# A change to a kernel

A Trainium2 kernel in raw Bass. Each change is traced through the code before it is run; then its result is given, and at the end why.

## The inputs

From the reference program:

~~~python
kernel_name = 'mk_prb_d1_jaxref_r8_616b84'
~~~

The reference program's inputs, by name, type and shape:

~~~text
L0_attn_x: float32 [4, 512, 128]
L0_attn_w_qkv: float32 [384, 128]
L0_attn_w_proj: float32 [128, 128]
L0_attn_b_proj: float32 [128]
L0_attn_rel_bias_table: float32 [32, 16]
L0_ffn_q_nw: float32 [255, 128]
L0_ffn_q_nb: float32 [255]
L0_ffn_q_w1: float32 [256, 128, 16]
L0_ffn_q_b1: float32 [256, 16]
L0_ffn_q_w2: float32 [256, 16, 128]
L0_ffn_q_b2: float32 [256, 128]
L0_ffn_k_nw: float32 [255, 128]
L0_ffn_k_nb: float32 [255]
L0_ffn_k_w1: float32 [256, 128, 16]
L0_ffn_k_b1: float32 [256, 16]
L0_ffn_k_w2: float32 [256, 16, 128]
L0_ffn_k_b2: float32 [256, 128]
L0_ffn_v_nw: float32 [255, 128]
L0_ffn_v_nb: float32 [255]
L0_ffn_v_w1: float32 [256, 128, 16]
L0_ffn_v_b1: float32 [256, 16]
L0_ffn_v_w2: float32 [256, 16, 128]
L0_ffn_v_b2: float32 [256, 128]
L0_ffn_f_nw: float32 [255, 128]
L0_ffn_f_nb: float32 [255]
L0_ffn_f_w1: float32 [256, 128, 16]
L0_ffn_f_b1: float32 [256, 16]
L0_ffn_f_w2: float32 [256, 16, 128]
L0_ffn_f_b2: float32 [256, 128]
~~~

## The kernel

This version passes the check below. Parts that the changes do not touch are left out, as marked.

~~~python
from contextlib import ExitStack
import concourse.bass as bass
from concourse import mybir
F32 = mybir.dt.float32
F32R = mybir.dt.float32r
BF16 = mybir.dt.bfloat16
I32 = mybir.dt.int32
ALU = mybir.AluOpType
ACT = mybir.ActivationFunctionType
X = mybir.AxisListType.X
P = 128
NB, NS = 4, 512
KT = NS // P
NT = NB * KT
H, D = 16, 8
HG = 4
HR = P // HG
NG = H // HG
# ... lines 19 to 21 left out
STRIP = 2 * NS - P
LEAVES, LW, NODES = 256, 16, 256
LB = P // LW
BLK = LEAVES // LB
TILES = NT + BLK
GT = 4
LOGIT_BANKS = (2, 3, 4, 5, 6, 7, 0, 1)
GROUPS = TILES // GT
GPS = GROUPS // NG
NTREE = 3
TF = 3
ROW = P + 1
WROW = 2 * P + 1
U = HG * KT
LAG = 4
SLOTS = U + LAG
WEIGH_AT = 5
STAGES = [(0, "x0"), (2, "h0"), (4, "m0"), (5, "x1"), (6, "y0"), (8, "h1"), (10, "m1"), (11, "x2"), (12, "y1"),
# ... lines 40 to 46 stand in the diff
FG = 6
F_PE = "x0 x1 h0 m0 x2 h1 m1 x3 y0 h2 m2 x4 y1 h3 m3 x5 y2 h4 m4 y3 h5 m5 y4 y5".split()
F_DVE = "x0 x1 x2 m0 x3 m1 y0 x4 m2 y1 x5 m3 y2 m4 y3 m5 y4 y5".split()
QK_AT = (1, 3, 5, 7, 9, 11, 13, 15)
ATT_TILES, ATT_FROM = (0, 5, 5, 6), (0, 2, 2, 0)
# ... lines 52 to 56 left out
def window(kt):
    return max(0, P * kt - SAT), min(NS, P * kt + P + SAT)
# ... lines 59 to 63 left out
def build(nc, x, wq, wk, wv, wp, bp, table, onehot, cf, cb, nw, nb, wl, b2, out):
    bias_hi = nc.dram_tensor("bias_hi", [H, 2 * NS], F32).ap()
    bias_lo = nc.dram_tensor("bias_lo", [H, 2 * NS], F32).ap()
    bias_bf = nc.dram_tensor("bias_bf", [H, 2 * NS], BF16).ap()
    xs = [nc.dram_tensor(f"xs{t}", [TILES * P, ROW], F32).ap() for t in range(2)]
    ys = [nc.dram_tensor(f"ys{t}", [TILES * P, P], F32).ap() for t in range(NTREE)]
    ctx = ExitStack()
    with ctx:
        def sb(name, shape, dt=F32):
            return ctx.enter_context(nc.sbuf_tensor(name, shape, dt))
        xnT = sb("xnT", [P, NB * NS])
        u_hi = sb("u_hi", [P, H, WIN], F32R)
        u_lo = sb("u_lo", [P, H, WIN], F32R)
        strip = sb("strip", [P, H, STRIP], BF16)
        qs = sb("qs", [P, 2, NS], F32R)
        km = sb("km", [P, 2, HG, NS], F32R)
        ks = sb("ks", [P, NS])
        pt = sb("pt", [P, 2, HG, NS])
        osb = sb("osb", [P, NS])
        v_all = sb("v_all", [P, NT, P])
        v_aug = sb("v_aug", [P, 2, KT, HG, HR])
        b_pT = sb("b_pT", [P, NS])
        mx = sb("mx", [P, KT, P])
        att = sb("att", [P, KT, P])
        attT = sb("attT", [P, NS])
        acc = sb("acc", [P, NT, P])
        wq_s = sb("wq_s", [P, NG, P])
        wk_s = sb("wk_s", [P, NG, P])
        wv_s = sb("wv_s", [P, P])
        wp_s = sb("wp_s", [P, P])
        rc = sb("rc", [P, KT, HG])
        far = sb("far", [P, 2, H])
        cst = sb("cst", [P, C_N])
        rev_r = sb("rev_r", [P, P], F32R)
        cbt = sb("cbt", [P, 2, P], BF16)
        xr = sb("xr", [P, NT, ROW])
        yt = sb("yt", [P, NTREE, NT, P])
        xl = sb("xl", [P, 2, GT, ROW])
        wt = sb("wt", [P, 2, GT, WROW])
        xTs = sb("xTs", [P, GT, P])
        hr = sb("hr", [P, GT, P])
        hm = sb("hm", [P, GT, P])
        yl = sb("yl", [P, GT, P])
        slot = sb("slot", [P, NTREE + 1, NT], I32)
        leaf = sb("leaf", [P, NTREE + 1, NT], I32)
# ... lines 109 to 115 stand in the diff
        end = strip[:].rearrange("p a b -> p (a b)").bitcast(F32)
        tok = lambda a: a.rearrange("p (t c) -> p t c", c=P)
        f_hi = km[0:H, 0, 0:2].rearrange("p a b -> p (a b)")
        f_lo = km[0:H, 0, 2:4].rearrange("p a b -> p (a b)")
        f_bf = attT[0:H, :].bitcast(BF16)
        bpb = att[:, 0, :]
        tab_s = osb[0:BUCKETS, 0:H]
        qT = [flat(t[:]) for t in (xTs, hr, hm, yl)]
        kT = wt[:].rearrange("p a b c -> p (a b c)")
        b_ex = [xl[:].rearrange("p a b c -> p (a b c)")[:, i * NS:(i + 1) * NS] for i in range(2)]
        f_wt = end[:, 0:FG * GT * WROW].rearrange("p (q t c) -> p q t c", q=FG, c=WROW)
        f_xl = yt[:].rearrange("p a b c -> p (a b c)")[:, 0:FG * GT * ROW].rearrange("p (q t c) -> p q t c", q=FG, c=ROW)
        f_xTs, f_hr, f_hm, f_yl = (tuple(pt[:, k // 2, k % 2 * 2 + i].rearrange("p (t c) -> p t c", c=P)
                                         for i in range(2)) for k in range(4))
        ps = ctx.enter_context(nc.psum_tensor("ps", [P, 8, NS], F32))
        OB, WB = 4, 6
        BB = {"x": 5, "h": 5, "m": 7, "y": 7}
        TB = lambda g: BB["m"] if g == NG - 1 else WB
# ... lines 134 to 140 stand in the diff
            "fx0 fx1 fx2 fx3 fx4 fx5 fw0 fw1 fw2 fw3 fw4 fw5 f_st0 f_st1 f_x f_xs f_h f_hr f_m f_hm f_y f_yl "
            "g_y g_b g_o0 g_o1 g_o2 g_o3 t_ps t_sb s_ps s_mx s_ex pT_ps pT_sb o_ps y_sb y_add dv d_out").split()}
        LX, LW_ = (S["lx0"], S["lx1"]), (S["lw0"], S["lw1"])
        FX, FW = ([S[f"{n}{q}"] for q in range(FG)] for n in ("fx", "fw"))
        FST = [S["f_st0"], S["f_st1"]]
        block = ctx.enter_context(nc.Block())
        def f_weights(eng, m, q, tiles):
            for k in tiles:
                e = eng.value_load(ew[0:1, bass.ds(m * GT + (TF * TILES + k), 1)], min_val=0, max_val=4 * BLK - 1)
                eng.dma_start(f_wt[:, q, k, :], wl[bass.ds(e, 1), :, :].rearrange("a p c -> p (a c)")).then_inc(FW[q], 16)
        @block.sync
        def _(sp):
            for n, k in CREDIT.items():
                sp.sem_inc(S[n], k)
            sp.dma_start(acc[:], x.rearrange("b (t p) c -> p (b t) c", p=P)).then_inc(S["d_x"], 16)
            sp.dma_start(cst[:], cf).then_inc(S["d_c"], 16)
            sp.dma_start(cbt[:], cb).then_inc(S["d_c"], 16)
            for i, t in enumerate((xTs, hr)):
                sp.dma_start(flat(t[0:BUCKETS]), onehot[:, i * NS:(i + 1) * NS]).then_inc(S["d_f"], 16)
            sp.dma_start(tab_s, table).then_inc(S["d_f"], 16)
            sp.dma_start(bpb, bass.AP(tensor=bp.tensor, offset=0, ap=[[0, P], [1, P]])).then_inc(S["d_w"], 16)
            for dst, src in ((wv_s, wv), (wp_s, wp), (wq_s, wq), (wk_s, wk)):
                sp.dma_start(dst[:], src).then_inc(S["d_w"], 16)
            for i, bucket in enumerate((BUCKETS // 2 - 1, BUCKETS - 1)):
                sp.dma_start(far[:, i, :], bass.AP(tensor=table.tensor, offset=bucket * H, ap=[[0, P], [1, H]])
                             ).then_inc(S["d_w"], 16)
            sp.wait_ge(S["z_mx"], 1)
            n = 3
            zeros = flat(mx[:])[:, 0:n * ROW].unsqueeze(1).to_broadcast([P, TILES // n, n * ROW])
            for t in range(2):
                sp.dma_start(xs[t].rearrange("(p a r) c -> p a (r c)", p=P, r=n),
                             zeros).then_inc(S["d_z"], 16)
            sp.wait_ge(S["tab_sb"], 3)
            sp.dma_start(bias_hi, f_hi.bitcast(F32)).then_inc(S["d_b"], 16)
            sp.dma_start(bias_lo, f_lo.bitcast(F32)).then_inc(S["d_b"], 16)
            sp.dma_start(bias_bf, f_bf).then_inc(S["d_b"], 16)
            sp.wait_ge(S["ln_out"], 4)
            sp.dma_start(t3[:, 0:3 * NODES].rearrange("p (a n) -> p a n", n=NODES), nw[:, 0:3, :]).then_inc(S["d_n"], 16)
            sp.dma_start(t3[:, 3 * NODES:6 * NODES].rearrange("p (a n) -> p a n", n=NODES),
                         bass.AP(tensor=nb.tensor, offset=0, ap=[[0, P], [NODES, 3], [1, NODES]])).then_inc(S["d_n"], 16)
            sp.wait_ge(S["d_b"], 48)
            for dst, tab in ((u_hi, bias_hi), (u_lo, bias_lo)):
                sp.dma_start(dst[:].bitcast(F32), bass.AP(tensor=tab.tensor, offset=NS - P - SAT,
                                                          ap=[[1, P], [2 * NS, H], [1, WIN]])).then_inc(S["d_u"], 16)
            sp.dma_start(strip[:], bass.AP(tensor=bias_bf.tensor, offset=0,
                                           ap=[[1, P], [2 * NS, H], [1, STRIP]])).then_inc(S["d_u"], 16)
# ... lines 187 to 189 left out
            def blocks(n):
                return [sp.value_load(ew[0:1, bass.ds(n * GT + k, 1)], min_val=0, max_val=4 * BLK - 1) for k in range(GT)]
# ... lines 192 to 203 left out
                             ).then_inc(S["st"], 16)
            def tree(t, following):
                n0 = t * GROUPS
                with sp.Fori(0, GROUPS // 2 - 1) as i:
                    for par in range(2):
# ... lines 209 to 222 stand in the diff
                weights(blocks(par), par)
            for t in range(NTREE):
                tree(t, t + 1 < NTREE)
            sp.wait_ge(S["max"], U * NB * NG + CREDIT["max"])
# ... lines 227 to 233 stand in the diff
            for q in range(FG):
                f_rows(q, q)
            def f_store(m, q):
                sp.wait_ge(S["f_yl"], m + 1 + CREDIT["f_yl"])
                sp.dma_start(ys[0][bass.ds(m * GT * P, GT * P), :].rearrange("(t p) c -> p t c", p=P), f_yl[q % 2]
# ... lines 239 to 249 left out
            for b in range(NB):
                sp.wait_ge(S[f"g_o{b}"], 16 * KT)
                sp.dma_start(out[b].rearrange("(t p) c -> p t c", p=P), acc[:, b * KT:(b + 1) * KT, :]).then_inc(S["d_out"], 16)
            sp.wait_ge(S["d_out"], 16 * NB)
        @block.gpsimd
        def _(pool):
            pool.memset(flat(mx[:]), 0.0).then_inc(S["z_mx"], 1)
            pool.memset(xr[:, :, P:ROW], 0.0).then_inc(S["ones"], 1)
            pool.memset(v_aug[:].rearrange("p a b c d -> p (a b c d)"), 1.0).then_inc(S["ones"], 1)
            def scatter(t):
# ... lines 260 to 262 left out
                for k in range(NT):
                    pool.indirect_dma_start(out=xs[t % 2][:, :], out_offset=bass.IndirectOffsetOnAxis(ap=slot[:, t, k:k + 1], axis=0),
                                            in_=xr[:, k, :], in_offset=None).then_inc(S["d_sc"], 16)
                pool.wait_ge(S["d_sc"], 16 * NT * (t + 1))
# ... lines 267 to 271 left out
                    fetch(yt[:, t, k, :], b2, leaf[:, t, k:k + 1], ALU.bypass, S["g_b"])
            def gather(t):
                pool.wait_ge(S["g_b"], 16 * NT * (t + 1))
                pool.wait_ge(S["st"], 16 * GROUPS * (t + 1) + CREDIT["st"])
# ... lines 276 to 281 stand in the diff
            pool.wait_ge(S["id"], NTREE)
            gather_b2(0)
            gather_b2(1)
            scatter(2)
# ... lines 286 to 291 stand in the diff
                fetch(acc[:, k, :], b2, leaf[:, TF, k:k + 1], ALU.add, S["g_b"])
            pool.wait_ge(S["g_b"], 16 * NT * (TF + 1))
            for q in range(2):
                pool.wait_ge(FST[q], 16 * (GROUPS // 2) + CREDIT["f_st0"])
            for k in range(NT):
                fetch(acc[:, k, :], ys[0], slot[:, TF, k:k + 1], ALU.add, S[f"g_o{k // KT}"])
        @block.vector
        def _(dve):
            V = nc.vector
            count = [0]
            def then(ins):
                count[0] += 1
                ins.then_inc(S["dv"], 1)
                dve.wait_ge(S["dv"], count[0])
            col = lambda c, n=1: cst[:, c:c + n]
            lg_bank = lambda k: bank(k).rearrange("p (t n) -> p t n", n=NODES)
            HT = NT // 2
            def norm(src, k, diff):
                for half in (slice(0, HT), slice(HT, NT)):
                    then(V.tensor_reduce(st[:, k, half], src[:, half, :], X, ALU.add))
# ... lines 312 to 318 stand in the diff
                dve.wait_ge(S["rt_out"], nth)
                then(V.reciprocal(r, st[:, 5, :]))
                then(V.tensor_tensor(e, r, r, ALU.mult))
                then(V.tensor_tensor(e, e, v, ALU.mult))
                then(V.tensor_scalar(e, e, -0.5, 1.5, ALU.mult, ALU.add))
                then(V.tensor_tensor(v, r, e, ALU.mult))
            dve.wait_ge(S["d_x"], 16)
            norm(acc[:], 0, tok(t1))
            V.tensor_scalar(st[:, 1, :], st[:, 1, :], 1.0 / P, EPS_LN, ALU.mult, ALU.add).then_inc(S["rt_in"], 1)
            inverse_root(1, 1)
            dve.sem_inc(S["ln_r"], 1)
# ... lines 330 to 335 stand in the diff
            dve.wait_ge(S["rt_out"], 2)
            then(V.tensor_scalar(st[:, 6, :], st[:, 5, :], 1e-18, None, ALU.max))
            then(V.reciprocal(st[:, 6, :], st[:, 6, :]))
            then(V.tensor_tensor(st[:, 6, :], st[:, 6, :], st[:, 3, :], ALU.mult))
            then(V.tensor_tensor(st[:, 6, :], st[:, 6, :], st[:, 5, :], ALU.add))
            V.tensor_scalar(st[:, 3, :], st[:, 6, :], 0.5, EPS_SD, ALU.mult, ALU.add).then_inc(S["rt_in"], 1)
            inverse_root(3, 3)
            dve.sem_inc(S["ln_r"], 1)
# ... lines 344 to 361 stand in the diff
                part = lambda a, n: wb[:, a * NT:(a + n) * NT].rearrange("p (t n) -> p t n", n=n)
                for nth, k in enumerate(LOGIT_BANKS):
                    dve.wait_ge(S["lg"], 8 * t + nth + 1)
                    V.tensor_tensor(bits[:, 2 * k:2 * k + 2, :], lg_bank(k), nbv.unsqueeze(1).to_broadcast([P, 2, NODES]),
# ... lines 366 to 368 left out
                for lv in range(5):
                    n = 1 << lv
                    nxt = part(at, 2 * n).rearrange("p t (j two) -> p t j two", two=2)
                    b = bits[:, :, n - 1:2 * n - 1]
                    if lv == 0:
                        V.tensor_scalar(nxt[:, :, :, 0], b, -1.0, 1.0, ALU.mult, ALU.add)
                        then(V.tensor_copy(nxt[:, :, :, 1], b))
                    else:
                        then(V.tensor_tensor(nxt[:, :, :, 1], here, b, ALU.mult))
                        then(V.tensor_tensor(nxt[:, :, :, 0], here, nxt[:, :, :, 1], ALU.subtract))
# ... lines 379 to 381 left out
                for n, nm in ((64, 2.0), (32, 4.0)):
                    kids = low.rearrange("p t (j two) -> p t j two", two=2)
                    dif, nxt = part(at, n), part(at + n, n)
                    then(V.tensor_tensor(dif, kids[:, :, :, 1], kids[:, :, :, 0], ALU.subtract))
                    then(V.scalar_tensor_tensor(dif, dif, nm, bits[:, :, n - 1:2 * n - 1], ALU.add, ALU.mult))
                    then(V.tensor_tensor(nxt, dif, kids[:, :, :, 0], ALU.add))
                    low, at = nxt, at + 2 * n
                then(V.tensor_tensor(low, low, col(C_B8, BLK).unsqueeze(1).to_broadcast([P, NT, BLK]), ALU.add))
                then(V.tensor_tensor(low, low, here, ALU.mult))
                then(V.tensor_reduce(st[:, 4, :], low, X, ALU.add))
                then(V.tensor_scalar(leaf[:, t, :], st[:, 4, :], float(LEAVES * t), None, ALU.add))
                then(V.tensor_scalar(whole[:, 0:NT], leaf[:, t, :], LB - 1, None, ALU.bitwise_and))
                dve.wait_ge(S["rk"], t + 1)
                c = lambda i, n=BLK: sm[:, i, 0:n]
                then(V.tensor_scalar(whole[:, NT:NT + BLK], ps[:, 1, 0:BLK], float(P - 1), None, ALU.add))
                then(V.tensor_scalar(whole[:, NT:NT + BLK], whole[:, NT:NT + BLK], -P, None, ALU.bitwise_and))
                then(V.tensor_copy(c(0), whole[:, NT:NT + BLK]))
                V.memset(c(2), 1.0)
                then(V.memset(c(3), 0.0))
                then(V.tensor_tensor_scan(c(3), c(2), c(0), 0.0, ALU.mult, ALU.add))
                then(V.tensor_tensor(c(1), c(3), c(0), ALU.subtract))
                rows = work[:, 32 * NT:64 * NT].rearrange("p (t n) -> p t n", n=BLK)
                V.tensor_tensor(rows, bank(0).rearrange("p (t n) -> p t n", n=BLK),
                                c(1).unsqueeze(1).to_broadcast([P, NT, BLK]), ALU.add).then_inc(S["rt"], 1)
                dve.wait_ge(S["rt"], t + 1)
                then(V.tensor_tensor(rows, rows, here, ALU.mult))
                then(V.tensor_reduce(st[:, 5, :], rows, X, ALU.add))
                V.tensor_copy(slot[:, t, :], st[:, 5, :])
# ... lines 410 to 421 stand in the diff
            nbs = t3[:, 3 * NODES:6 * NODES]
            then(V.tensor_scalar(nbs, nbs, -1.0, None, ALU.mult))
            dve.wait_ge(S["xT_sb"], 4)
            for t in range(NTREE):
                route(t, nbs[:, t * NODES:(t + 1) * NODES], bits_a, t1)
            def split_q(n, par):
                dve.wait_ge(S["h"], 2 * n + 2)
                V.scalar_tensor_tensor(qs[:, par], qs[:, par].bitcast(F32), col(C_LQ), bank(PJ[0]), ALU.mult, ALU.add
                                       ).then_inc(S["qs"], 1)
            def split_k(n, par):
                dve.wait_ge(S["h"], 2 * n + 1)
                dve.wait_ge(S["km"], HG * n + 1)
                V.scalar_tensor_tensor(ks[:], ks[:], col(C_LK), bank(PJ[1]), ALU.mult, ALU.add).then_inc(S["ks"], 1)
                dve.wait_ge(S["ks"], n + 1 + CREDIT["ks"])
                for j in range(HG):
                    V.tensor_scalar(km[:, par, j], ks[:], col(C_HEAD + j), col(C_ONE + j), ALU.mult, ALU.add
                                    ).then_inc(S["km"], 1)
            def row_max(n, g, u):
                qt, j = divmod(u, HG)
                dve.wait_ge(S["p1"], U * n + u + 1)
                dve.sem_inc(S["tick"], 1)
                b0 = P * qt
                V.tensor_tensor_reduce(out=bank(u % 2), in0=bank(u % 2), in1=strip[:, HG * g + j, b0:b0 + NS],
                                       scale=1.0, scalar=LOWEST, op0=ALU.add, op1=ALU.max,
                                       accum_out=mx[:, qt, HR * j + 24:HR * j + 25]).then_inc(S["max"], 1)
            def sub_max(n, par):
                dve.wait_ge(S["mt"], n + 1)
                V.tensor_tensor(qs[:, par], qs[:, par].bitcast(F32), bank(WB), ALU.subtract).then_inc(S["qs2"], 1)
            def normalise(n, b, g):
# ... lines 451 to 453 left out
                o = bank(TB(g)).rearrange("p (t j r) -> p t j r", t=KT, r=HR)
# ... lines 455 to 457 left out
                V.tensor_tensor(a, o[:, :, :, 0:D], rc[:].unsqueeze(3).to_broadcast([P, KT, HG, D]), ALU.mult
                                ).then_inc(S["norm"], 1)
            def add_out(b):
                dve.wait_ge(S["pr"], b + 1 + CREDIT["pr"])
                a = acc[:, bass.ds(b * KT, KT), :]
                V.tensor_tensor(a, a, bank(TB(NG - 1)).rearrange("p (t c) -> p t c", c=P), ALU.add).then_inc(S["acc"], 1)
            def stage(k, n):
                if k == "m":
# ... lines 466 to 468 left out
                    V.scalar_tensor_tensor(flat(hm[:]), bank(BB[k]), col(C_LEAF), flat(hr[:]), ALU.is_equal, ALU.mult
                                           ).then_inc(S["hm"], 1)
                elif k == "y":
                    dve.wait_ge(S["yy"], n + 1 + CREDIT["yy"])
                    dve.wait_ge(S["st"], 16 * n + CREDIT["st"])
                    V.tensor_copy(flat(yl[:]), bank(BB[k])).then_inc(S["yl"], 1)
            def attention(k, i):
                if k == "s":
                    dve.wait_ge(S["s_ps"], i + 1)
                    V.tensor_reduce(st[:, 6, i:i + 1], bank(BB["x"]), X, ALU.max, negate=True).then_inc(S["s_mx"], 1)
                else:
                    dve.wait_ge(S["o_ps"], i + 1)
                    then(V.reciprocal(st[:, 7, i:i + 1], st[:, 5, i:i + 1]))
                    V.scalar_tensor_tensor(xr[:, i, 0:P], ps[:, BB["m"], 0:P], st[:, 7, i:i + 1], xr[:, i, 0:P],
                                           ALU.mult, ALU.add).then_inc(S["y_sb"], 1)
            def step(b, g, nxt, tree):
                n = b * NG + g
# ... lines 486 to 500 left out
                if g == NG - 1:
# ... lines 502 to 505 left out
            dve.wait_ge(S["d_u"], 48)
            split_k(0, 0)
            split_q(0, 0)
            dve.wait_ge(S["d_z"], 32)
            for u in range(U):
                row_max(0, 0, u)
            sub_max(0, 0)
            with dve.Fori(0, NTREE) as b:
                for g in range(NG):
# ... lines 515 to 523 stand in the diff
            bits_f = end[:, 1024:3072].bitcast(BF16).rearrange("p (t n) -> p t n", n=NODES)
            route(TF, nbf, bits_f, end[:, 3072:5120])
            with dve.Fori(0, GROUPS // FG) as i:
                for what in F_DVE:
                    q = int(what[1])
                    m, par = i * FG + q, q % 2
                    if what[0] == "x":
                        dve.wait_ge(S["f_x"], m + 1)
                        dve.wait_ge(S["f_h"], m - 1 + CREDIT["f_h"])
                        V.tensor_copy(flat(f_xTs[par]), bank(par)).then_inc(S["f_xs"], 1)
                    elif what[0] == "m":
# ... lines 535 to 537 left out
                        V.scalar_tensor_tensor(flat(f_hm[par]), bank(4 + par), col(C_LEAF), flat(f_hr[par]), ALU.is_equal, ALU.mult
                                               ).then_inc(S["f_hm"], 1)
                    else:
                        dve.wait_ge(S["f_y"], m + 1 + CREDIT["f_y"])
                        dve.wait_ge(FST[par], i * (16 * FG // 2) + (16 * (q // 2) + CREDIT["f_st0"]))
                        V.tensor_copy(flat(f_yl[par]), bank(6 + par)).then_inc(S["f_yl"], 1)
        @block.scalar
        def _(act):
            A = nc.scalar
            def root(nth, k):
                act.wait_ge(S["rt_in"], nth)
                A.activation(st[:, 5, :], st[:, k, :], ACT.Sqrt).then_inc(S["rt_out"], 1)
            for k, (src, diff, dst) in enumerate(((acc, tok(t1), tok(t1)), (tok(t1), tok(t3), xr))):
                for i in range(NT):
                    if i % (NT // 2) == 0:
                        act.wait_ge(S["ln_m"], 2 * k + i // (NT // 2) + 1)
                    last = A.activation(tok(t2)[:, i], src[:, i], ACT.Square, bias=st[:, 2 * k, i:i + 1],
                                        accum_out=st[:, 2 * k + 1, i:i + 1])
                last.then_inc(S["ln_sq"], 1)
# ... lines 557 to 562 left out
                act.wait_ge(S["ln_sub"], k + 1)
                for i in range(NT // 2, NT):
                    last = A.activation(dst[:, i, 0:P], diff[:, i], ACT.Copy, scale=st[:, 2 * k + 1, i:i + 1])
                last.then_inc(S["ln_out"], 1)
            for k in range(4):
                act.wait_ge(S["xT_ps"], k + 1)
                A.activation(xnT[:, k * NS:(k + 1) * NS], bank(k), ACT.Copy).then_inc(S["xT_sb"], 1)
            for k in range(4):
                act.wait_ge(S["v_ps"], k + 1)
                A.activation(flat(v_all[:, 4 * k:4 * k + 4, :]), bank(k), ACT.Copy).then_inc(S["v_sb"], 1)
# ... lines 573 to 578 stand in the diff
                    act.wait_ge(S["p2"], U * n + 1)
                    A.activation(qs[:, par], bank(PJ[0]), ACT.Copy).then_inc(S["h"], 1)
                else:
                    act.wait_ge(S["km"], HG * n + 1)
                    A.activation(ks[:].bitcast(F32R), bank(PJ[1]), ACT.Copy).then_inc(S["h"], 1)
            def values(n, b, g, par):
                act.wait_ge(S["pv"], KT * n + 4)
                A.activation(v_aug[:, par, :, :, 0:D],
                             v_all[:, bass.ds(b * KT, KT), g * HG * D:(g + 1) * HG * D].rearrange("p t (j d) -> p t j d", d=D),
                             ACT.Copy).then_inc(S["vr"], 1)
            def exps(n, g, u):
                kt, j = divmod(u, HG)
                act.wait_ge(S["p2"], U * n + u + 1 + CREDIT["p2"])
                act.wait_ge(S["pv"], KT * n + kt - 1 + CREDIT["pv"])
                lo, hi = window(kt)
                cuts = [(a, b_, c) for a, b_, c in ((0, lo, far[:, 1, HG * g + j:HG * g + j + 1]), (lo, hi, 0.0),
                                                    (hi, NS, far[:, 0, HG * g + j:HG * g + j + 1])) if b_ > a]
                for a, b_, c in cuts:
                    last = A.activation(pt[:, kt % 2, j, a:b_], ps[:, 2 + u % 2, a:b_], ACT.Exp, bias=c)
                last.then_inc(S["ex"], 1)
            def stage(k, n, par):
                if k == "x":
                    act.wait_ge(S["xT"], n + 1)
                    act.wait_ge(S["hh"], n + CREDIT["hh"])
                    A.activation(flat(xTs[:]), bank(BB[k]), ACT.Copy).then_inc(S["xTs"], 1)
                elif k == "h":
                    act.wait_ge(S["hh"], n + 1 + CREDIT["hh"])
                    act.wait_ge(S["hm"], n + CREDIT["hm"])
                    for i in range(GT):
                        last = A.activation(hr[:, i, :], ps[:, BB[k], i * P:(i + 1) * P], ACT.Relu, bias=wt[:, par, i, 2 * P:WROW])
                    last.then_inc(S["hr"], 1)
            def qk_out(t):
                act.wait_ge(S["t_ps"], t + 1)
                if t == 0:
                    act.wait_ge(S["st"], 16 * NTREE * GROUPS + CREDIT["st"])
                b_ = t // 2
                A.activation(kT[:, b_ * NS:(b_ + 1) * NS] if t % 2 else qT[b_], bank(BB["xm"[t % 2]]), ACT.Copy,
                             scale=1.0 if t % 2 else float(P) ** -0.5).then_inc(S["t_sb"], 1)
            def attention(k, i):
                if k == "s":
# ... lines 619 to 621 left out
                    A.activation(b_ex[i % 2], bank(BB["x"]), ACT.Exp, bias=st[:, 6, i:i + 1], accum_out=st[:, 5, i:i + 1]
                                 ).then_inc(S["s_ex"], 1)
                else:
# ... lines 625 to 627 left out
                    A.activation(b_pT[:], bank(BB["m"]), ACT.Copy).then_inc(S["pT_sb"], 1)
            def step(b, g, nxt, tree):
                n = b * NG + g
                if nxt and g > 0:
                    high(n + 1, 1, 1 - g % 2)
                for slot_ in range(SLOTS):
                    if slot_ < U:
# ... lines 635 to 644 left out
                        qk_out(QK_AT.index(slot_))
                act.wait_ge(S["pv"], KT * n + KT + CREDIT["pv"])
                act.wait_ge(S["ot"], n + CREDIT["ot"])
                A.activation(osb[:], bank(OB), ACT.Copy).then_inc(S["osb"], 1)
                if g == NG - 1:
# ... lines 650 to 655 stand in the diff
            act.wait_ge(S["ones"], 2)
            high(0, 1, 0)
            high(0, 0, 0)
            values(0, 0, 0, 0)
            act.wait_ge(S["d_b"], 48)
            act.wait_ge(S["wsc"], 3)
            high(1, 1, 1)
            high(1, 0, 1)
            with act.Fori(0, NTREE) as b:
                for g in range(NG):
# ... lines 666 to 674 stand in the diff
                act.wait_ge(S["f_hm"], m - 1 + CREDIT["f_hm"])
                for k in range(GT):
                    last = A.activation(f_hr[q % 2][:, k, :], ps[:, 2 + q % 2, k * P:(k + 1) * P], ACT.Gelu,
                                        bias=f_wt[:, q, k, 2 * P:WROW])
                last.then_inc(S["f_hr"], 1)
# ... lines 680 to 686 stand in the diff
                for q in range(FG):
                    f_hidden(i, q)
                    if q >= 2:
                        f_next(i, q - 2)
                for q in range(FG - 2, FG):
# ... lines 692 to 695 left out
        def _(pe):
            T = nc.tensor
            ident = cst[:, C_ID:C_ID + P]
            quarter = lambda b_, k: ps[:, b_, k * P:(k + 1) * P]
            pe.wait_ge(S["d_f"], 48)
            for i, t in enumerate((xTs, hr)):
# ... lines 702 to 708 stand in the diff
                    for i in range(4):
                        last = T.transpose(quarter(b0 + k, i), src(4 * k + i), ident)
                    last.then_inc(S[done], 1)
            pe.wait_ge(S["ln_out"], 2)
            transposes(lambda i: tok(t1)[:, i, :], 0, "xT_ps")
            pe.wait_ge(S["d_w"], 16 * 7)
            pe.wait_ge(S["xT_sb"], 4)
            for k in range(4):
# ... lines 717 to 722 stand in the diff
                for k in banks:
                    for i in range(2):
                        last = T.matmul(ps[:, k, i * NODES:(i + 1) * NODES], src[:, (2 * k + i) * P:(2 * k + i + 1) * P], w,
                                        start=True, stop=True)
                    last.then_inc(S["lg"], 1)
            def ranks(t, work):
                wb = work.bitcast(BF16)
                o = wb[:, 30 * NT:62 * NT].rearrange("p (t n) -> p t n", n=BLK)
                tri, ones = cbt[:, 0], cbt[:, 1]
                pe.wait_ge(S["oh5"], t + 1)
                T.matmul(bank(0), tri, wb[:, 30 * NT:62 * NT], start=True, stop=False)
                for i in range(NT - 1):
                    T.matmul(ps[:, 0, (i + 1) * BLK:], ones, o[:, i:i + 1, :].to_broadcast([P, NT - 1 - i, BLK]),
                             start=False, stop=i == NT - 2)
                for i in range(NT):
                    last = T.matmul(ps[:, 1, 0:BLK], ones, o[:, i, :], start=i == 0, stop=i == NT - 1)
                last.then_inc(S["rk"], 1)
            pe.wait_ge(S["v_sb"], 4)
            pe.wait_ge(S["xT_sb"], 8)
            pe.wait_ge(S["d_n"], 32)
            nws = [t3[:, t * NODES:(t + 1) * NODES] for t in range(NTREE)]
            logits(xn2T, nws[0])
            for t in range(NTREE):
                if t + 1 < NTREE:
                    pe.wait_ge(S["bit"], 8 * t + 8)
                    logits(xn2T, nws[t + 1], LOGIT_BANKS[0:4])
                ranks(t, t1)
                if t + 1 < NTREE:
                    logits(xn2T, nws[t + 1], LOGIT_BANKS[4:6])
                    pe.wait_ge(S["rt"], t + 1)
                    logits(xn2T, nws[t + 1], LOGIT_BANKS[6:8])
            def project(n, b, g, which):
                T.matmul(bank(PJ[which]), (wq_s, wk_s)[which][:, g, :], xnT[:, bass.ds(b * NS, NS)], start=True, stop=True
                         ).then_inc(S["proj"], 1)
            def scores_q(n, u, par):
# ... lines 758 to 762 left out
                pe.wait_ge(S["max"], U * n + u - 1 + CREDIT["max"])
                T.matmul(bank(u % 2), qs[:, par, qt * P:(qt + 1) * P], backward(km[:, par, j, :]), start=True, stop=True
                         ).then_inc(S["p1"], 1)
            def scores_k(n, g, u, par):
# ... lines 767 to 769 left out
                pe.wait_ge(S["ex"], U * n + u - 1 + CREDIT["ex"])
                lo, hi = window(kt)
                u0 = lo - P * kt + SAT
                T.matmul(bank(2 + u % 2), km[:, par, j, kt * P:(kt + 1) * P], qs[:, par, :], start=True, stop=False)
                for half, stop in ((u_hi, False), (u_lo, True)):
                    last = T.matmul(ps[:, 2 + u % 2, lo:hi], rev_r[:], half[:, HG * g + j, u0:u0 + hi - lo], start=False, stop=stop)
                last.then_inc(S["p2"], 1)
            def weigh(n, kt, par):
                pe.wait_ge(S["ex"], U * n + HG * kt + HG + CREDIT["ex"])
# ... lines 779 to 781 left out
                for j in range(HG):
                    last = T.matmul(ps[HR * j:HR * j + HR, OB, :], v_aug[:, par, kt, j, :], pt[:, kt % 2, j, :],
                                    start=kt == 0, stop=kt == KT - 1)
                last.then_inc(S["pv"], 1)
            def max_rows(n, b, g):
                pe.wait_ge(S["max"], U * n + U + CREDIT["max"])
# ... lines 788 to 791 left out
                for k in range(KT):
                    last = T.transpose(quarter(WB, k), mx[:, k, :], ident)
                last.then_inc(S["mt"], 1)
            def tokens_first(n, g, tree):
                pe.wait_ge(S["osb"], n + 1 + CREDIT["osb"])
                if g < NG - 1:
# ... lines 798 to 800 left out
                else:
                    pe.wait_ge(S["y_sb"], NT)
# ... lines 803 to 805 left out
            def output(b):
                pe.wait_ge(S["norm"], b * NG + NG)
                for k in range(KT):
                    last = T.transpose(quarter(TB(NG - 1), k), att[:, k, :], ident)
                last.then_inc(S["at"], 1)
                pe.wait_ge(S["ats"], b + 1)
                for k in range(KT):
                    last = T.matmul(quarter(TB(NG - 1), k), attT[:, k * P:(k + 1) * P], wp_s[:], start=True, stop=True)
                last.then_inc(S["pr"], 1)
            def stage(k, n, half, par):
# ... lines 816 to 827 left out
                elif k == "m":
                    pe.wait_ge(S["yl"], n + CREDIT["yl"])
                    for i in range(GT):
                        last = T.transpose(quarter(BB[k], i), xl[:, par, i, P:ROW].to_broadcast([P, P]), ident)
# ... lines 832 to 837 left out
            def qk_in(t):
                if t == 0:
                    pe.wait_ge(S["hr"], NTREE * GROUPS + CREDIT["hr"])
                    pe.wait_ge(S["yl"], NTREE * GROUPS + CREDIT["yl"])
                    pe.wait_ge(S["g_y"], 16 * NT * 2)
                elif t == 1:
                    pe.wait_ge(S["acc"], NB - 1 + CREDIT["acc"])
# ... lines 845 to 849 left out
            def attention(k, i):
                b_, c = divmod(i, KT)
                if k == "s":
                    if i == 0:
                        pe.wait_ge(S["t_sb"], 2 * NB)
                    else:
                        pe.wait_ge(S["s_ex"], i)
                    T.matmul(bank(BB["x"]), qT[b_][:, c * P:(c + 1) * P], kT[:, b_ * NS:(b_ + 1) * NS], start=True, stop=True
                             ).then_inc(S["s_ps"], 1)
                elif k == "p":
                    pe.wait_ge(S["s_ex"], i + 1)
                    if i >= 1:
                        pe.wait_ge(S["y_sb"], i)
# ... lines 863 to 873 left out
            def step(b, g, nxt, tree):
                n = b * NG + g
# ... lines 876 to 880 left out
                for slot_ in range(SLOTS):
                    if slot_ < U:
# ... lines 883 to 891 left out
                    for k, i in stages(tree, g, slot_):
                        if k == "m" and i == 0:
                            pe.wait_ge(S["acc"], b + CREDIT["acc"])
                        stage(k, tree * GROUPS + i, tree * (GROUPS // 2) + i // 2, i % 2)
                    for k, i in reversed(attend(ATT_PE, tree, g, slot_)):
                        attention(k, i)
                    if tree is None and g == 0 and slot_ in QK_AT:
                        qk_in(QK_AT.index(slot_))
                if g == NG - 1:
# ... lines 901 to 906 stand in the diff
                    output(b)
            pe.wait_ge(S["wsc"], 3)
            pe.wait_ge(S["rt"], NTREE)
            project(0, 0, 0, 1)
            project(0, 0, 0, 0)
            for u in range(U):
# ... lines 913 to 915 left out
            project(1, 0, 1, 0)
            pe.wait_ge(S["d_u"], 48)
            with pe.Fori(0, NTREE) as b:
                for g in range(NG):
# ... lines 920 to 931 stand in the diff
                for what in F_PE:
                    q = int(what[1])
                    m, par = i * FG + q, q % 2
                    if what[0] == "x":
# ... lines 936 to 947 left out
                    elif what[0] == "m":
                        pe.wait_ge(S["f_hm"], m - 1 + CREDIT["f_hm"])
                        for k in range(GT):
                            last = T.transpose(quarter(4 + par, k), f_xl[:, q, k, P:P + 1].to_broadcast([P, P]), ident)
# ... lines 952 to 958 left out
def bucket_of(distance):
    import numpy as np
    edges = np.array([1, 2, 3, 4, 5, 6, 7, 8, 12, 16, 23, 32, 46, 64, 91])
    return (distance > 0) * (BUCKETS // 2) + np.searchsorted(edges, np.abs(distance), side="right")
def constants():
    import numpy as np
    p = np.arange(P)
    c = np.zeros((P, C_N), np.float32)
    c[:, C_ID:C_ID + P] = np.eye(P)
    c[:, C_LQ] = -((p % HR >= 2 * D) & (p % HR < 3 * D)).astype(np.float32)
    c[:, C_LK] = -((p % HR >= D) & (p % HR < 2 * D)).astype(np.float32)
    for j in range(HG):
        c[:, C_HEAD + j] = (p // HR == j) & (p % HR < 3 * D)
# ... lines 972 to 978 stand in the diff
    onehot = bucket_of(NS - 1 - d)[None, :] == np.arange(BUCKETS)[:, None]
    return c, tri, onehot.astype(np.float32)
def kernel(**inp):
    import ml_dtypes
    import numpy as np
    import concourse.bacc as bacc
    from concourse.bass_utils import run_bass_kernel_spmd
    a = {k: np.asarray(v) for k, v in inp.items()}
    c, tri, onehot = constants()
    w = a["L0_attn_w_qkv"]
    def spread(w_part, parts):
        o = np.zeros((P, NG, HG, HR), np.float32)
        v = w_part.T.reshape(P, NG, HG, D)
        for k in range(parts):
            o[:, :, :, k * D:(k + 1) * D] = v
        return o.reshape(P, NG, P)
    trees = "qkvf"
    get = lambda t, n: a[f"L0_ffn_{t}_{n}"]
    nw = np.zeros((P, 4, NODES), np.float32)
    nb = np.zeros((4, NODES), np.float32)
    wl = np.zeros((4, BLK, P, WROW), np.float32)
    b2 = np.zeros((4 * LEAVES, P), np.float32)
    for i, t in enumerate(trees):
        nw[:, i, :NODES - 1] = get(t, "nw").T
        nb[i, :NODES - 1] = get(t, "nb")
        wl[i, :, :, 0:P] = get(t, "w1").reshape(BLK, LB, P, LW).transpose(0, 2, 1, 3).reshape(BLK, P, P)
        wl[i, :, :, P:2 * P] = get(t, "w2").reshape(BLK, P, P)
        wl[i, :, :, 2 * P] = get(t, "b1").reshape(BLK, P)
        b2[i * LEAVES:(i + 1) * LEAVES] = get(t, "b2")
    arrays = {
        "x": a["L0_attn_x"], "wq": spread(w[0:P], 3), "wk": spread(w[P:2 * P], 3),
        "wv": np.ascontiguousarray(w[2 * P:].T), "wp": np.ascontiguousarray(a["L0_attn_w_proj"].T),
        "bp": a["L0_attn_b_proj"], "table": a["L0_attn_rel_bias_table"], "onehot": onehot, "cf": c,
        "cb": tri.astype(ml_dtypes.bfloat16), "nw": nw, "nb": nb, "wl": wl.reshape(4 * BLK, P, WROW), "b2": b2,
# ... lines 1013 to 1015 left out
    out = nc.dram_tensor("out", (NB, NS, P), F32, kind="ExternalOutput").ap()
    build(nc, *args, out)
    r = run_bass_kernel_spmd(nc, [{f"in_{k}": np.ascontiguousarray(v) for k, v in arrays.items()}], core_ids=[0])
    return r.results[0]["out"]
~~~

## The check

Each version is built for the chip and then run in the instruction-level simulator with its race detector on. The run must end, and the outputs must be finite and agree with the reference within bounds. A version can fail by a data race, a semaphore race, a deadlock, NaN or inf, wrong values, a read of memory that it has not written, or a refusal by the build. The simulator fills memory that was never written with NaN and refuses most reads of bytes that still belong to an earlier tile. The race detector takes semaphore waits and drains, with what follows from them, as order. Queue order serves between TensorE's matmuls and transposes, except in the row-tile case below; on another engine it does not order a compute instruction's write after an earlier compute instruction's read, whatever the distance. It also counts as data races, when nothing orders them, two engines on one PSUM bank and 32-partition quadrant, reads included; two matmuls from different row tiles of one tiling mode into one bank and quadrant; and two Pool instructions in which different Q7 cores both read or both write the same 16 partitions, the cores being counted from each operand's start partition. A wait on an engine's compute instruction covers its earlier compute instructions. Most reads of SBUF or PSUM bytes last written under another tensor's name are refused, padding included.

## Change 1, to the kernel above

~~~diff
--- before.py
+++ after.py
@@ -40,7 +40,7 @@
           (14, "h2"), (16, "m2"), (19, "y2")]
 EPS_LN, EPS_SD = 1e-5, 1e-5
 LOWEST = -3.0e38
-C_ID, C_LQ, C_LK, C_HEAD, C_ONE, C_LEAF, C_B8, C_T, C_REV, C_N = 0, 128, 129, 130, 134, 138, 139, 171, 219, 347
+C_ID, C_LQ, C_LK, C_HEAD, C_ONE, C_LEAF, C_B8, C_T, C_REV, C_N = 0, 128, 129, 130, 134, 138, 139, 171, 172, 300
 CREDIT = {"ks": 1, "km": 1, "max": 2, "acc": 1, "osb": 1, "pv": 8, "p2": 17, "ot": 1, "pr": 1, "at": 1, "ex": 2,
           "yl": 1, "hr": 1, "hh": 1, "hm": 1, "mk": 1, "yy": 1, "st": 16,
           "f_xs": 2, "f_h": 2, "f_hr": 2, "f_hm": 2, "f_y": 2, "f_yl": 2, "f_st0": 16, "f_st1": 16}
@@ -109,7 +109,8 @@
         ew = sb("ew", [P, (NTREE + 1) * TILES], I32)
         st = sb("st", [P, 8, NT])
         whole = sb("whole", [P, NT + BLK], I32)
-        sm = sb("sm", [P, 5, TILES])
+        ewc = sb("ewc", [P, NTREE + 1], I32)
+        sm = sb("sm", [P, 5, BLK])
         flat = lambda a: a.rearrange("p a b -> p (a b)")
         t1, t2, t3 = flat(pt[:, 0]), flat(pt[:, 1]), flat(yt[:, 0])
         xn2T = flat(yt[:, 1])
@@ -134,7 +135,7 @@
         PJ = (1, 0)
         bank = lambda i: ps[:, i, :]
         S = {n: ctx.enter_context(nc.semaphore(n)) for n in (
-            "d_x d_c d_w d_u d_b d_f d_z d_n d_sc z_mx "
+            "d_ew0 d_ew1 d_ew2 d_ew3 d_x d_c d_w d_u d_b d_f d_z d_n d_sc z_mx "
             "sl tick rt_in rt_out ones ln_m ln_r ln_sub ln_sq ln_out xT_ps xT_sb tab_ps tab_sb v_ps v_sb lg bit oh5 rk rt id wsc "
             "proj p1 mt p2 pv ot at pr h ex osb ats vr qs ks km max qs2 rc norm acc "
             "lx0 lx1 lw0 lw1 st xT xTs hh hr mk hm yy yl "
@@ -209,14 +210,14 @@
                         m = i * 2 + par
                         turn(t, m, par, m + n0, (t, m + 2))
                 if following:
-                    sp.wait_ge(S["id"], t + 2)
+                    sp.wait_ge(S[f"d_ew{t + 1}"], 16)
                     sp.wait_ge(S["d_sc"], 16 * NT * (t + 2))
                 for par in range(2):
                     turn(t, GROUPS - 2 + par, par, n0 + GROUPS - 2 + par, (t + 1, par) if following else None)
             def f_rows(m, q):
                 sp.dma_start(f_xl[:, q], xs[TF % 2][bass.ds(m * GT * P, GT * P), :].rearrange("(t p) c -> p t c", p=P)
                              ).then_inc(FX[q], 16)
-            sp.wait_ge(S["id"], 1)
+            sp.wait_ge(S["d_ew0"], 16)
             sp.wait_ge(S["d_sc"], 16 * NT)
             for par in range(2):
                 rows(0, par, par)
@@ -227,7 +228,7 @@
             sp.dma_start(end[:, 0:NODES], nw[:, TF, :]).then_inc(S["d_n"], 16)
             sp.dma_start(end[:, NODES:2 * NODES], bass.AP(tensor=nb.tensor, offset=TF * NODES, ap=[[0, P], [1, NODES]])
                          ).then_inc(S["d_n"], 16)
-            sp.wait_ge(S["id"], TF + 1)
+            sp.wait_ge(S["d_ew3"], 16)
             for q in range(FG):
                 f_weights(sp, q, q, range(GT // 2))
             sp.wait_ge(S["d_sc"], 16 * NT * (TF + 1))
@@ -276,6 +277,10 @@
                 for k in range(NT):
                     fetch(yt[:, t, k, :], ys[t], slot[:, t, k:k + 1], ALU.add, S["g_y"])
                 pool.wait_ge(S["g_y"], 16 * NT * (t + 1))
+            pool.wait_ge(S["d_w"], 16 * 7)
+            pool.wait_ge(S["ln_sub"], 1)
+            pool.wait_ge(S["ln_sq"], 1)
+            nc.gpsimd.tensor_tensor(acc[:], acc[:], bpb.unsqueeze(1).to_broadcast([P, NT, P]), ALU.add).then_inc(S["wsc"], 1)
             pool.wait_ge(S["d_z"], 32)
             scatter(0)
             scatter(1)
@@ -286,6 +291,9 @@
             gather_b2(2)
             for t in range(NTREE):
                 gather(t)
+            pool.wait_ge(S["acc"], NB + CREDIT["acc"])
+            pool.wait_ge(S["y_sb"], NT)
+            nc.gpsimd.tensor_tensor(acc[:], acc[:], xr[:, :, 0:P], ALU.add).then_inc(S["y_add"], 1)
             scatter(TF)
             pool.wait_ge(S["y_add"], 1)
             for k in range(NT):
@@ -312,7 +320,18 @@
                     then(V.tensor_scalar(st[:, k, half], st[:, k, half], -1.0 / P, None, ALU.mult))
                     dve.sem_inc(S["ln_m"], 1)
                 V.tensor_tensor(diff, src, st[:, k, :].unsqueeze(2).to_broadcast([P, NT, P]), ALU.add).then_inc(S["ln_sub"], 1)
+                if k == 2:
+                    table_low()
                 dve.wait_ge(S["ln_sq"], k // 2 + 1)
+            rev = ps[0:H, WB - 1:WB + 1, :]
+            two = lambda a: a.rearrange("p (a b) -> p a b", a=2)
+            def table_high():
+                dve.wait_ge(S["tab_ps"], 1)
+                V.tensor_copy(two(f_hi), rev).then_inc(S["tab_sb"], 1)
+            def table_low():
+                dve.wait_ge(S["tab_sb"], 1)
+                V.tensor_tensor(two(f_lo), rev, two(f_hi).bitcast(F32), ALU.subtract).then_inc(S["tab_sb"], 1)
+                V.tensor_copy(two(f_bf), rev).then_inc(S["tab_sb"], 1)
             def inverse_root(k, nth):
                 v, r, e = st[:, k, :], st[:, 6, :], st[:, 7, :]
                 dve.wait_ge(S["rt_in"], nth)
@@ -330,6 +349,7 @@
             dve.wait_ge(S["ln_sub"], 1)
             V.tensor_tensor(tok(t1)[:, 0:HT], tok(t1)[:, 0:HT], st[:, 1, 0:HT].unsqueeze(2).to_broadcast([P, HT, P]), ALU.mult
                             ).then_inc(S["ln_out"], 1)
+            table_high()
             dve.wait_ge(S["ln_out"], 2)
             norm(tok(t1), 2, tok(t3))
             V.tensor_scalar(st[:, 3, :], st[:, 3, :], 1.0 / (P - 1), None, ALU.mult).then_inc(S["rt_in"], 1)
@@ -344,18 +364,10 @@
             dve.wait_ge(S["ln_sub"], 2)
             V.tensor_tensor(xr[:, 0:HT, 0:P], tok(t3)[:, 0:HT], st[:, 3, 0:HT].unsqueeze(2).to_broadcast([P, HT, P]), ALU.mult
                             ).then_inc(S["ln_out"], 1)
-            dve.wait_ge(S["tab_ps"], 1)
-            rev = ps[0:H, WB - 1:WB + 1, :]
-            two = lambda a: a.rearrange("p (a b) -> p a b", a=2)
-            V.tensor_copy(two(f_hi), rev).then_inc(S["tab_sb"], 1)
-            dve.wait_ge(S["tab_sb"], 1)
-            V.tensor_tensor(two(f_lo), rev, two(f_hi).bitcast(F32), ALU.subtract).then_inc(S["tab_sb"], 1)
-            V.tensor_copy(two(f_bf), rev).then_inc(S["tab_sb"], 1)
             dve.wait_ge(S["d_w"], 16 * 7)
             dve.wait_ge(S["d_c"], 32)
             V.tensor_copy(rev_r[:], col(C_REV, P)).then_inc(S["wsc"], 1)
             V.tensor_scalar(wq_s[:], wq_s[:], float(D) ** -0.5, None, ALU.mult).then_inc(S["wsc"], 1)
-            V.tensor_tensor(acc[:], acc[:], bpb.unsqueeze(1).to_broadcast([P, NT, P]), ALU.add).then_inc(S["wsc"], 1)
             dve.wait_ge(S["ones"], 2)
             def route(t, nbv, bits, work):
                 wb = work.bitcast(BF16)
@@ -410,12 +422,9 @@
                 if t:
                     dve.wait_ge(S["d_sc"], 16 * NT * t)
                 V.tensor_copy(xr[:, :, P], whole[:, 0:NT]).then_inc(S["sl"], 1)
-                past = wb[:, 62 * NT:62 * NT + TILES * BLK].rearrange("p (t n) -> p t n", n=BLK)
-                then(V.tensor_tensor(past, c(3).unsqueeze(1).to_broadcast([P, TILES, BLK]),
-                                     col(C_T, TILES).unsqueeze(2).to_broadcast([P, TILES, BLK]), ALU.is_le))
-                then(V.tensor_reduce(c(4, TILES), past, X, ALU.add))
-                then(V.tensor_scalar(ew[:, t * TILES:(t + 1) * TILES], c(4, TILES), float(BLK - 1), float(BLK * t),
-                                     ALU.min, ALU.add))
+                then(V.tensor_scalar(c(2), c(3), col(C_T), None, ALU.is_le))
+                then(V.tensor_reduce(sm[:, 4, 0:1], c(2), X, ALU.add))
+                then(V.tensor_scalar(ewc[:, t:t + 1], sm[:, 4, 0:1], float(BLK - 1), float(BLK * t), ALU.min, ALU.add))
                 dve.sem_inc(S["id"], 1)
             bits_a = yt[:, 2].rearrange("p a b -> p (a b)").bitcast(BF16).rearrange("p (t n) -> p t n", n=NODES)
             dve.wait_ge(S["d_n"], 32)
@@ -515,9 +524,6 @@
                     step(b, g, (b, g + 1) if g + 1 < NG else (b + 1, 0), b)
             for g in range(NG):
                 step(NB - 1, g, (NB - 1, g + 1) if g + 1 < NG else None, None)
-            dve.wait_ge(S["acc"], NB + CREDIT["acc"])
-            dve.wait_ge(S["y_sb"], NT)
-            V.tensor_tensor(acc[:], acc[:], xr[:, :, 0:P], ALU.add).then_inc(S["y_add"], 1)
             dve.wait_ge(S["d_n"], 64)
             nbf = end[:, NODES:2 * NODES]
             then(V.tensor_scalar(nbf, nbf, -1.0, None, ALU.mult))
@@ -573,6 +579,11 @@
             for k in range(4):
                 act.wait_ge(S["xT_ps"], 4 + k + 1)
                 A.activation(xn2T[:, k * NS:(k + 1) * NS], bank(4 + k), ACT.Copy).then_inc(S["xT_sb"], 1)
+            def tile_blocks(t):
+                act.wait_ge(S["id"], t + 1)
+                act.dma_start(ew[0:1, t * TILES:(t + 1) * TILES], ewc[0:TILES, t:t + 1]).then_inc(S[f"d_ew{t}"], 16)
+            for t in range(NTREE):
+                tile_blocks(t)
             def high(n, which, par):
                 act.wait_ge(S["proj"], 2 * n + 2 - which)
                 if which == 0:
@@ -650,6 +661,10 @@
                     if nxt:
                         high(n + 2, 1, 1)
                         high(n + 2, 0, 1)
+                    else:
+                        for k in range(4):
+                            act.wait_ge(S["xT_ps"], 8 + k + 1)
+                            A.activation(xnT[:, k * NS:(k + 1) * NS], bank(k), ACT.Copy).then_inc(S["xT_sb"], 1)
                     act.wait_ge(S["at"], b + 1 + CREDIT["at"])
                     act.wait_ge(S["pr"], b + CREDIT["pr"])
                     A.activation(attT[:], bank(TB(g)), ACT.Copy).then_inc(S["ats"], 1)
@@ -666,9 +681,6 @@
                     step(b, g, (b, g + 1) if g + 1 < NG else (b + 1, 0), b)
             for g in range(NG):
                 step(NB - 1, g, (NB - 1, g + 1) if g + 1 < NG else None, None)
-            for k in range(4):
-                act.wait_ge(S["xT_ps"], 8 + k + 1)
-                A.activation(xnT[:, k * NS:(k + 1) * NS], bank(4 + k), ACT.Copy).then_inc(S["xT_sb"], 1)
             def f_hidden(i, q):
                 m = i * FG + q
                 act.wait_ge(S["f_h"], m + 1 + CREDIT["f_h"])
@@ -680,7 +692,8 @@
             def f_next(i, q):
                 act.wait_ge(S["f_y"], i * FG + (q + 1 + CREDIT["f_y"]))
                 f_weights(act, i * FG + (q + FG), q, range(GT // 2, GT))
-            act.wait_ge(S["id"], TF + 1)
+            tile_blocks(TF)
+            act.wait_ge(S["d_ew3"], 16)
             for q in range(FG):
                 f_weights(act, q, q, range(GT // 2, GT))
             with act.Fori(0, GROUPS // FG - 1) as i:
@@ -702,7 +715,6 @@
                 b_ = WB - 1 + i
                 last = T.matmul(ps[0:H, b_, :], tab_s, flat(t[0:BUCKETS]), start=True, stop=True)
             last.then_inc(S["tab_ps"], 1)
-            pe.wait_ge(S["tab_sb"], 3)
             pe.wait_ge(S["d_c"], 32)
             def transposes(src, b0, done):
                 for k in range(4):
@@ -717,6 +729,7 @@
                 for i in range(4):
                     last = T.matmul(quarter(k, i), xnT[:, (4 * k + i) * P:(4 * k + i + 1) * P], wv_s[:], start=True, stop=True)
                 last.then_inc(S["v_ps"], 1)
+            pe.wait_ge(S["tab_sb"], 3)
             pe.wait_ge(S["ln_out"], 4)
             transposes(lambda i: xr[:, i, 0:P], 4, "xT_ps")
             def logits(src, w, banks=LOGIT_BANKS):
@@ -901,6 +914,10 @@
                     if nxt:
                         max_rows(n + 1, nxt[0], 0)
                         project(n + 2, nxt[0], 1, 1)
+                    else:
+                        pe.wait_ge(S["ex"], U * NB * NG + CREDIT["ex"])
+                        pe.wait_ge(S["y_sb"], NT)
+                        transposes(lambda i: xr[:, i, 0:P], 0, "xT_ps")
                     tokens_first(n, g, tree)
                     if nxt:
                         project(n + 2, nxt[0], 1, 0)
@@ -920,12 +937,11 @@
                     step(b, g, (b, g + 1) if g + 1 < NG else (b + 1, 0), b)
             for g in range(NG):
                 step(NB - 1, g, (NB - 1, g + 1) if g + 1 < NG else None, None)
-            pe.wait_ge(S["acc"], NB + CREDIT["acc"])
-            pe.wait_ge(S["y_sb"], NT)
-            transposes(lambda i: xr[:, i, 0:P], 4, "xT_ps")
             pe.wait_ge(S["xT_sb"], 12)
             pe.wait_ge(S["d_n"], 64)
-            logits(xnT, end[:, 0:NODES])
+            logits(xnT, end[:, 0:NODES], LOGIT_BANKS[0:5])
+            pe.wait_ge(S["acc"], NB + CREDIT["acc"])
+            logits(xnT, end[:, 0:NODES], LOGIT_BANKS[5:8])
             ranks(TF, end[:, 3072:5120])
             pe.wait_ge(S["rt"], TF + 1)
             with pe.Fori(0, GROUPS // FG) as i:
@@ -972,7 +988,7 @@
         c[:, C_ONE + j] = p == HR * j + 3 * D
     c[:, C_LEAF] = p // LW
     c[:, C_B8:C_B8 + BLK] = LB * np.arange(BLK)
-    c[:, C_T:C_T + TILES] = P * np.arange(TILES)
+    c[:, C_T] = P * p
     c[:, C_REV:C_REV + P] = np.eye(P)[::-1]
     tri = np.stack([(p[:, None] < p[None, :]).astype(np.float32), np.ones((P, P), np.float32)], axis=1)
     d = np.arange(2 * NS)
~~~

### Trace

1. Hunks in order.
- Constants: `C_T` becomes one column (171); `C_REV` 172; `C_N` 300.
- New `ewc` [P, 4] I32; `sm` becomes [P, 5, BLK].
- New semaphores `d_ew0` to `d_ew3`.
- SP: three `id` waits become waits on `d_ew{t+1}`, `d_ew0`, `d_ew3` at 16.
- Pool: takes `acc += bpb` (increments `wsc`) and `acc += xr` (increments `y_add`).
- DVE: `table_high` moves before the second `norm`, `table_low` inside it; banks 5 and 6, `tab_sb`.
- DVE: both `acc` adds removed; `route` now writes `ewc[:, t]` through `sm` rows 2 and 4.
- ACT: `tile_blocks(t)` DMAs `ewc` to `ew[0:1]`; the last `xnT` copies move into the final step, banks 0 to 3; `id` wait becomes `tile_blocks(TF)` plus `d_ew3`.
- PE: `tab_sb >= 3` moves later; the last transposes move into the final step, banks 0 to 3; last `logits` split around the `acc` wait.
- Host: `c[:, C_T] = P * p`.

2. Block index. `BLK` = 256/8 = 32, `TILES` = 48. Old: tile k counts entries of `c(3)` that are ≤ 128k, on every partition. New: partition p counts entries ≤ 128p. `c(3)` derives from `ps[:, 1, 0:BLK]`, a matmul with `ones`, so all partitions hold the same row; partition k gives tile k's value. `c(0)` to `c(3)` are 32 wide and `sm[:, 4, 0:1]` fits. `C_REV` spans 172 to 299, inside 300. `c(2)` is overwritten in route t and reset by `V.memset(c(2), 1.0)` in route t+1; the `then` on the reduce that read it lies between. The values are unchanged.

3. The `ew` DMA. Source 48 partitions by one I32, destination one partition by 48; same dtype, so ACT may issue it: the Trainium skill, "DMA: Bandwidth & Descriptors", ties only cast and accumulate to GpSimd, and each side takes its partitions from dim 0. `ewc[:, t]` is written under `then` before `sem_inc(S["id"], 1)`, and `act.wait_ge(S["id"], t + 1)` follows. Readers: SP waits `d_ew0` before tree 0, `d_ew1` and `d_ew2` before the look-ahead turns, `d_ew3` before `f_weights`; ACT waits `d_ew3`. Each semaphore gets one DMA of 16. Does ACT block on `id >= 3` something the routes need? The routes need `xT_sb` 8, issued above `tile_blocks`; PE's `project` already waits `rt >= 3`. No cycle forms.

4. First Pool add. It writes `acc`, whose readers are the DVE reduces, the DVE add that increments `ln_sub`, and ACT's Square ending in `ln_sq`. Pool waits `ln_sub >= 1`, `ln_sq >= 1`, and `d_w >= 112` for `bpb`. `wsc` is only waited at 3, its total. `bpb` is `att[:, 0, :]`, rewritten by `normalise` downstream of PE's `wsc >= 3`. All operands start at partition 0 in SBUF, so each core keeps its own partitions. Covered.

5. Second Pool add. It waits `acc >= 5` and `y_sb >= 16`, the waits the DVE version had. It reads `xr[:, :, 0:P]`; route TF writes column P only. `scatter(TF)` only reads `xr`, and `pool.wait_ge(S["y_add"], 1)` still precedes the fetches into `acc`. `gather(2)` needs `st`, which does not depend on `y_add`, so the position cannot stall.

6. Tables. `table_high` waits `tab_ps >= 1` and raises `tab_sb` to 1; `table_low` waits 1 before reading `f_hi`, then raises it to 3. Between the table matmuls and its wait PE now uses banks 0 to 3 only; `transposes(..., 4, ...)` into banks 4 to 7 stands after `tab_sb >= 3`. `table_low` is defined before `norm` is called with k = 2. Is `ln_out` disturbed? No increment of it moved.

7. Final transposes, PE, n = 15. Banks 2 and 3 were read by `exps`; `ex >= 256 + 2` covers all 256. Banks 0 and 1 were last touched by `row_max(15, ·)`, before `sub_max` increments `qs2`; the wait on `qs2` in `scores_k` is left out, as it is in the passing code, where `scores_k` reads `qs`. `y_sb >= 16` is also waited by `tokens_first` at g = 3, the next call. ACT then waits `xT_ps` 9 to 12 after its `osb` copy and before `at`; PE issues the transposes before `tokens_first` waits on `osb`, so neither blocks the other. `xnT` was last read by PE projections that precede the transposes.

8. Last logits against PSUM readers. `LOGIT_BANKS[0:5]` = 2, 3, 4, 5, 6, written after `xT_sb >= 12`. Bank 4: the `osb` copy precedes the `xnT` copies on ACT, covered by 12. Bank 5: ACT's last exp precedes them too, and DVE's max precedes that exp. Bank 6: `normalise(14)` is covered by `norm >= 16` in `output`. Bank 7, `TB(3)`, is read by `add_out(3)` and written after `acc >= 5`.

9. `d_n`. SP issues the two `end` DMAs after `max >= 258`; PE and DVE wait 64. The earlier pair was consumed at 32 long before. `strip`'s readers are the `row_max` calls, all counted.

10. The removed DVE block carried `acc >= 5` and `y_sb >= 16`, both increments by DVE itself. What follows it on DVE is `nbf`, then `route(TF)`. Does route TF write something `add_out(3)` or the attention steps still read? Its first waits are `lg` 25 to 32. 25 follows PE's `y_sb >= 16`; 30 to 32 follow `acc >= 5`. So the 30th covers `add_out(3)` and all earlier DVE work before `st[:, 4]`, `st[:, 5]`, `sm` and `xr[:, :, P]` are written. `bits_f` and `nbf` lie in `end`, ordered by `d_n >= 64`.

11. Old guarantee lost? Formerly `id >= 4` implied that the read of `xr` for `y_add` was done. Nothing later rewrites `xr[:, :, 0:P]` in the printed lines. `f_xl` aliases `yt`, loaded after `d_sc >= 64`, which follows the gathers on Pool. Pool accesses `acc` while `add_out` cannot run, by `acc >= 5`.

12. Does DVE touch a bank together with another engine? With `lg >= 25` DVE reads bank 2, which ACT left at `xT_sb` 11. Banks 7, 0, 1 are read after `lg` 30 to 32. `add_out(3)` on bank 7 overlaps PE writes to banks 2 to 6 only; the Trainium skill, "PSUM — Partial Sum Buffer", reports different banks as clean. `ranks` writes banks 0 and 1 after `oh5`, as before.

13. Space: `cst` shrinks by 188 bytes, `sm` by 320, `ewc` adds 16.

14. Weighing. No printed line leads to a race, a cycle or a changed value. The riskiest new access is `logits` into banks 2 to 6 ahead of the `acc` wait, closed by `pe.wait_ge(S["xT_sb"], 12)` and the `norm` wait in `output`; next come the transposes into banks 0 to 3, closed by the `ex` wait, and the partition-to-row DMA, whose shape handling the Trainium skill does not say. The forecast is a pass.

Verdict before the run: it passes the check (chance of passing: 66 in 100).

### Result

The version passed the check.

## Why change 1 passed

A near version failed with a semaphore race:

~~~text
SemaphoreRace: Activation (I-3755) increments semaphore 100:d_ew from 16 to 32 and is not ordered after SP (I-106)'s wait for it >= 16, which can be met by Activation (I-3753) (incremented it to 16) and also by this update: on hardware the wait may pass after either.
~~~

From that version to this one:

~~~diff
--- before.py
+++ after.py
@@ -136,5 +136,5 @@
         bank = lambda i: ps[:, i, :]
         S = {n: ctx.enter_context(nc.semaphore(n)) for n in (
-            "d_ew d_x d_c d_w d_u d_b d_f d_z d_n d_sc z_mx "
+            "d_ew0 d_ew1 d_ew2 d_ew3 d_x d_c d_w d_u d_b d_f d_z d_n d_sc z_mx "
             "sl tick rt_in rt_out ones ln_m ln_r ln_sub ln_sq ln_out xT_ps xT_sb tab_ps tab_sb v_ps v_sb lg bit oh5 rk rt id wsc "
             "proj p1 mt p2 pv ot at pr h ex osb ats vr qs ks km max qs2 rc norm acc "
@@ -211,5 +211,5 @@
                         turn(t, m, par, m + n0, (t, m + 2))
                 if following:
-                    sp.wait_ge(S["d_ew"], 16 * (t + 2))
+                    sp.wait_ge(S[f"d_ew{t + 1}"], 16)
                     sp.wait_ge(S["d_sc"], 16 * NT * (t + 2))
                 for par in range(2):
@@ -218,5 +218,5 @@
                 sp.dma_start(f_xl[:, q], xs[TF % 2][bass.ds(m * GT * P, GT * P), :].rearrange("(t p) c -> p t c", p=P)
                              ).then_inc(FX[q], 16)
-            sp.wait_ge(S["d_ew"], 16)
+            sp.wait_ge(S["d_ew0"], 16)
             sp.wait_ge(S["d_sc"], 16 * NT)
             for par in range(2):
@@ -229,5 +229,5 @@
             sp.dma_start(end[:, NODES:2 * NODES], bass.AP(tensor=nb.tensor, offset=TF * NODES, ap=[[0, P], [1, NODES]])
                          ).then_inc(S["d_n"], 16)
-            sp.wait_ge(S["d_ew"], 16 * (TF + 1))
+            sp.wait_ge(S["d_ew3"], 16)
             for q in range(FG):
                 f_weights(sp, q, q, range(GT // 2))
@@ -582,5 +582,5 @@
             def tile_blocks(t):
                 act.wait_ge(S["id"], t + 1)
-                act.dma_start(ew[0:1, t * TILES:(t + 1) * TILES], ewc[0:TILES, t:t + 1]).then_inc(S["d_ew"], 16)
+                act.dma_start(ew[0:1, t * TILES:(t + 1) * TILES], ewc[0:TILES, t:t + 1]).then_inc(S[f"d_ew{t}"], 16)
             for t in range(NTREE):
                 tile_blocks(t)
@@ -694,5 +694,5 @@
                 f_weights(act, i * FG + (q + FG), q, range(GT // 2, GT))
             tile_blocks(TF)
-            act.wait_ge(S["d_ew"], 16 * (TF + 1))
+            act.wait_ge(S["d_ew3"], 16)
             for q in range(FG):
                 f_weights(act, q, q, range(GT // 2, GT))
~~~

The weakest place is the new hand-over of the block indices: `tile_blocks(t)` DMAs `ewc[0:TILES, t:t + 1]` into `ew`, and SP reads `ew` with `value_load`. ACT issues the DMAs for t = 0, 1, 2 with only `act.wait_ge(S["id"], t + 1)` between them, and no printed line makes the second wait for the first to land or for SP's wait.

In the near version they all incremented one `d_ew`. The message names SP's wait for ">= 16" (I-106), likely `sp.wait_ge(S["d_ew"], 16)`, and two ACT increments, I-3753 to 16 and I-3755 to 32, likely t = 0 and t = 1. Either can meet the wait.

The rule comes from the message and from the Trainium skill, "DMA: Bandwidth & Descriptors": when two DMAs in flight share a semaphore and a wait takes less than their total, the later one's completions can fill the count before the earlier has landed; the page's advice is one semaphore per in-flight slot. The two agree. SP could then read tree 0's part of `ew` stale (not run).

`.then_inc(S[f"d_ew{t}"], 16)` keeps it right: each of `d_ew0` to `d_ew3` has one incrementing DMA, so 16 means that transfer landed. Before the change DVE wrote `ew` under `then`, and `id`, raised by DVE alone, ordered the readers.

The trace in hindsight. Step 3 decided it with "Each semaphore gets one DMA of 16", the property the near version lacked.

Step 11 is false in "loaded after `d_sc >= 64`": SP waits for `16 * NT * (TF + 1)`, which is 1024, and 64 is only the number of scatter DMAs; its conclusion that the load follows the gathers on Pool holds with 1024.

Step 9's "readers are the `row_max` calls, all counted" is not contradicted by any printed line: `max >= 258` with credit 2 counts 256 = `U * NB * NG`. All calls but the first 16, `row_max(0, 0, u)`, stand in the partly unprinted `step` body, so the claim rests on left-out lines. Step 11's "Nothing later rewrites `xr[:, :, 0:P]`" holds for printed lines.

Steps 7 (`qs2` wait) and 8 (banks 5, 6) also rested on left-out lines. The result settles, for the build and simulator only, that the partition-to-row DMA is accepted; the chip is not run.

To carry over. When a change moves a value from an engine write to repeated DMAs that another engine waits on one at a time, check whether two of them can be in flight on one semaphore; a wait for a partial count that either of them can meet then proves nothing about which landed.
